# A change to a kernel

A Trainium2 kernel in Tile for eight cores. Each change is traced through the code before it is run; then its result is given, and at the end why.

## The inputs

From the reference program:

~~~python
kernel_name = 'mk_xattn_ffn_d1_seqx_r4_040e11'
~~~

The reference program's inputs, by name, type and shape, before any split over the cores:

~~~text
x: bfloat16 [128, 128, 256]
ctx_1024: bfloat16 [128, 128, 256]
L0_xattn_Wq: bfloat16 [256, 256]
L0_xattn_bq: bfloat16 [256]
L0_xattn_Wk: bfloat16 [256, 256]
L0_xattn_bk: bfloat16 [256]
L0_xattn_Wv: bfloat16 [256, 256]
L0_xattn_bv: bfloat16 [256]
L0_xattn_Wo: bfloat16 [256, 256]
L0_xattn_bo: bfloat16 [256]
L0_ffn_router_w: bfloat16 [32, 256]
L0_ffn_router_b: bfloat16 [32]
L0_ffn_weights1: bfloat16 [32, 256, 64]
L0_ffn_bias1: bfloat16 [32, 64]
L0_ffn_weights2: bfloat16 [32, 64, 256]
L0_ffn_bias2: bfloat16 [32, 256]
~~~

## The kernel

This version passes the check below.

~~~python
import numpy as np
import ml_dtypes
import concourse.bass as bass
import concourse.tile as tile
from concourse import mybir
from concourse.libnrt import PhysicalAddress
from concourse.replica_groups import get_dma_mask_from_physical, logical_to_physical_core_id
BF = mybir.dt.bfloat16
F32 = mybir.dt.float32
I32 = mybir.dt.int32
AF = mybir.ActivationFunctionType
ALU = mybir.AluOpType
AX = mybir.AxisListType
P = 128
T = 16
D = 256
E = 32
G = 4
PHASES = ((0, 12, 128), (12, 16, 64))
XROWS = 8192
ALLC = ("core_a", "core_b", "hbm")
def input_shard_spec():
    return {"x": (ALLC, None, None), "ctx_1024": (ALLC, None, None)}
def _np_bf(a):
    return np.ascontiguousarray(np.asarray(a, dtype=np.float32).astype(ml_dtypes.bfloat16))
def kernel(tc, ins, outs):
    nc = tc.nc
    out = outs[0]
    x, ctx = ins["x"], ins["ctx_1024"]
    ident_d = nc.inline_tensor(_np_bf(np.eye(P)), name="c_ident")
    tri_d = nc.inline_tensor(_np_bf(np.triu(np.ones((P, P)), 1)), name="c_tri")
    par = (np.arange(P) // 16) % 2
    mask_d = nc.inline_tensor(np.stack([par == 0, par == 1], 1).astype(np.float32), name="c_mask")
    sel = np.zeros((P, P), np.float32)
    sel[0] = 1
    sel[64] = 1
    sel_d = nc.inline_tensor(_np_bf(sel), name="c_sel")
    sel64 = np.zeros((P, P), np.float32)
    sel64[0, :64] = 1
    sel64[64, 64:] = 1
    sel64_d = nc.inline_tensor(_np_bf(sel64), name="c_sel64")
    eb = np.stack([np.arange(E) * 128, np.arange(E) * 64])
    ebase_d = nc.inline_tensor(np.tile(eb[None], (P, 1, 1)).astype(np.float32), name="c_ebase")
    with (
        tc.sbuf_pool(name="const", bufs=1) as ap,
        tc.sbuf_pool(name="wk", bufs=2) as wk,
        tc.psum_pool(name="psS", bufs=2) as psS,
        tc.psum_pool(name="psA", bufs=1) as psA,
        tc.psum_pool(name="psM", bufs=3) as psM,
    ):
        xs = [nc.dram_tensor("xs_scratch%d" % k, (XROWS, D), BF) for k in range(2)]
        ys = [nc.dram_tensor("ys_scratch%d" % k, (XROWS, D), BF) for k in range(2)]
        ident = ap.tile([P, P], BF, name="ident")
        tri = ap.tile([P, P], BF, name="tri")
        ones = ap.tile([P, P], BF, name="ones")
        selt = ap.tile([P, P], BF, name="selt")
        selt64 = ap.tile([P, P], BF, name="selt64")
        mask = ap.tile([P, 2], F32, name="mask")
        ebase = ap.tile([P, 2, E], F32, name="ebase")
        w1 = ap.tile([P, E, 2, 64], BF, name="w1")
        w2 = ap.tile([P, 16, D], BF, name="w2")
        b2p = ap.tile([P, 16, D], BF, name="b2p")
        b1t = ap.tile([P, 16], F32, name="b1t")
        b1b = ap.tile([P, 16], BF, name="b1b")
        x2 = ap.tile([P, T, D], BF, name="x2")
        destf = ap.tile([P, T], F32, name="destf")
        desti = ap.tile([P, T], I32, name="desti")
        land = [ap.tile([P, 7, G * D], BF, name="land%d" % g) for g in range(4)]
        x_sb = ap.tile([P, T, D], BF, name="x_sb")
        c_sb = ap.tile([P, T, D], BF, name="c_sb")
        zt = ap.tile([P, 4 * D], BF, name="zt")
        nc.sync.dma_start(ident[:], ident_d[:, :])
        wsb = {}
        for n in ("Wq", "Wk", "Wv", "Wo"):
            wsb[n] = ap.tile([P, 2, D], BF, name="w_" + n)
        def ldw(eng, n):
            eng.dma_start(wsb[n][:], ins["L0_xattn_" + n][:, :].rearrange("(k p) d -> p k d", p=P))
        def ldx(g, n=G):
            s = slice(g * G, g * G + n)
            nc.sync.dma_start(x_sb[:, s, :], x[s, :, :].rearrange("b p d -> p b d"))
        def ldc(g, n=G):
            s = slice(g * G, g * G + n)
            nc.scalar.dma_start(c_sb[:, s, :], ctx[s, :, :].rearrange("b p d -> p b d"))
        ldx(0)
        ldc(0)
        ldw(nc.sync, "Wq")
        ldw(nc.scalar, "Wk")
        ldw(nc.scalar, "Wv")
        rw_sb = ap.tile([E, D], BF, name="rw_sb")
        nc.scalar.dma_start(rw_sb[:], ins["L0_ffn_router_w"][:, :])
        cols = {}
        cbt = ap.tile([P, 4, 2], BF, name="cbt")
        cft = ap.tile([P, 4, 2], F32, name="cft")
        for k, n in enumerate(("bq", "bk", "bv", "bo")):
            nc.gpsimd.dma_start(cbt[:, k, :], ins["L0_xattn_" + n][:].rearrange("(k p) -> p k", p=P))
            cols[n] = cft[:, k, :]
        nc.gpsimd.dma_start(mask[:], mask_d[:, :])
        ldw(nc.sync, "Wo")
        bo_bc = ap.tile([P, D], BF, name="bo_bc")
        nc.sync.dma_start(bo_bc[:], ins["L0_xattn_bo"][:].partition_broadcast(P))
        ldx(1)
        ldc(1)
        ldx(2)
        ldc(2)
        ldx(3)
        ldc(3)
        rb_bc = ap.tile([P, E], BF, name="rb_bc")
        nc.sync.dma_start(rb_bc[:], ins["L0_ffn_router_b"][:].partition_broadcast(P))
        nc.gpsimd.dma_start(tri[:], tri_d[:, :])
        nc.gpsimd.dma_start(ebase[:], ebase_d[:, :, :])
        mh = ap.tile([P, T], F32, name="mh")
        nc.vector.memset(mh[:], -0.5)
        nc.vector.memset(ones[:], 1.0)
        nc.vector.memset(zt[:], 0.0)
        V = ap.tile([P, T, 16, 17], BF, name="V")
        nc.vector.memset(V[:, :, :, 16:17], 1.0)
        nc.gpsimd.memset(b2p[:], 0.0)
        R = ap.tile([P, T + 2, E], BF, name="R")
        nc.vector.memset(R[:], 0.0)
        def late_loads():
            for k, n in ((0, 8), (1, 4)):
                nc.sync.dma_start(
                    xs[k][0 : n * 512, :].rearrange("(q p f) d -> p q (f d)", p=P, f=4),
                    zt[:].unsqueeze(1).to_broadcast([P, n, 4 * D]),
                )
            nc.sync.dma_start(w1[:], ins["L0_ffn_weights1"][:, :, :].rearrange("e (p k) h -> p e k h", k=2))
            for q in range(2):
                nc.sync.dma_start(
                    w2[64 * q : 64 * q + 64, :, :],
                    ins["L0_ffn_weights2"][:, :, :].rearrange("(j q) h d -> q h j d", q=2)[q],
                )
                nc.sync.dma_start(
                    b2p[64 * q : 64 * q + 1, :, :],
                    ins["L0_ffn_bias2"][:, :].rearrange("(j q) d -> q j d", q=2)[q : q + 1],
                )
                nc.sync.dma_start(
                    b1b[64 * q : 64 * q + 64, :],
                    ins["L0_ffn_bias1"][:, :].rearrange("(j q) h -> q h j", q=2)[q],
                )
            nc.sync.dma_start(selt[:], sel_d[:, :])
            nc.sync.dma_start(selt64[:], sel64_d[:, :])
        wqT = ap.tile([P, 2, D], BF, name="wqT")
        wkT = ap.tile([P, 2, D], BF, name="wkT")
        wvT = ap.tile([P, 2, D], BF, name="wvT")
        woR = ap.tile([P, 2, D + E], BF, name="woR")
        rwT = ap.tile([P, 2, 2, E], BF, name="rwT")
        bop = ap.tile([P, D + E], BF, name="bop")
        bof = ap.tile([P, D + E], F32, name="bof")
        sel2 = ap.tile([P, P], BF, name="sel2")
        nc.gpsimd.memset(sel2[:], 0.0)
        nc.gpsimd.memset(sel2[0:1, :], 1.0)
        nc.gpsimd.memset(sel2[32:33, :], 1.0)
        nc.gpsimd.memset(bop[:], 0.0)
        rbf = ap.tile([P, E], F32, name="rbf")
        bqs = ap.tile([P, 2], F32, name="bqs")
        Z = ap.tile([P, T, E], F32, name="Z")
        mv1 = ap.tile([P, T, 2], F32, name="mv1")
        mv2 = ap.tile([P, T, 2], F32, name="mv2")
        rs1 = ap.tile([P, T], F32, name="rs1")
        sd1 = ap.tile([P, T], F32, name="sd1")
        nm1 = ap.tile([P, T], F32, name="nm1")
        rs2 = ap.tile([P, T], F32, name="rs2")
        sd2 = ap.tile([P, T], F32, name="sd2")
        nm2 = ap.tile([P, T], F32, name="nm2")
        M = ap.tile([P, T, E], BF, name="M")
        def mm(shape, dt):
            return psM.tile(shape, dt, name="mm")
        gb = [dict() for _ in range(4)]
        def ln1_stats(t):
            st = wk.tile([P, 6], F32, name="st")
            nc.vector.bn_stats(st[:], x_sb[:, t, :])
            nc.vector.bn_aggr(mv1[:, t, :], st[:])
        def ln1_a(g):
            ts = slice(g * G, g * G + G)
            ve = wk.tile([P, G], F32, name="ve1")
            nc.vector.tensor_scalar(ve[:], mv1[:, ts, 1], 1e-5, None, ALU.add)
            nc.gpsimd.tensor_tensor(rs1[:, ts], ve[:], mh[:, 0:G], ALU.pow)
        def ln1_b(g):
            ts = slice(g * G, g * G + G)
            eng = nc.vector if g < 2 else nc.gpsimd
            gb[g]["xn"] = wk.tile([P, G, D], BF, name="xn")
            for i in range(G):
                t = g * G + i
                eng.tensor_scalar(gb[g]["xn"][:, i, :], x_sb[:, t, :], mv1[:, t, 0:1], rs1[:, t : t + 1], ALU.subtract, ALU.mult)
        def ln1_c(g):
            ts = slice(g * G, g * G + G)
            nc.vector.scalar_tensor_tensor(sd1[:, ts], mv1[:, ts, 1], 1e-5, rs1[:, ts], ALU.add, ALU.mult)
        def tr(g, nm):
            src = gb[g]["xn"][:] if nm == "xnT" else c_sb[:, g * G : g * G + G, :]
            pt = mm([P, 2, G, P], BF)
            for dk in range(2):
                for i in range(G):
                    nc.tensor.transpose(pt[:, dk, i, :], src[:, i, dk * P : dk * P + P], ident[:])
            d = wk.tile([P, 2, G * P], BF, name=nm)
            nc.vector.tensor_copy(d[:], pt[:].rearrange("p k a b -> p k (a b)"))
            gb[g][nm] = d
        def qk(g, p):
            b = gb[g]
            if p == 0:
                b["qT"] = wk.tile([P, 2, 512], BF, name="qT")
                b["kT"] = [wk.tile([P, 2, 512], BF, name="kT%d" % q) for q in range(2)]
            pk = mm([P, 512], F32)
            for dk in range(2):
                nc.tensor.matmul(pk[:], wkT[:, dk, p * P : p * P + P], b["cT"][:, dk, :], start=dk == 0, stop=dk == 1)
            kk = wk.tile([P, 512], BF, name="kk")
            nc.scalar.activation(kk[:], pk[:], AF.Identity, bias=cols["bk"][:, p : p + 1])
            pq = mm([P, 512], F32)
            for dk in range(2):
                nc.tensor.matmul(pq[:], wqT[:, dk, p * P : p * P + P], b["xnT"][:, dk, :], start=dk == 0, stop=dk == 1)
            nc.scalar.activation(b["qT"][:, p, :], pq[:], AF.Identity, bias=bqs[:, p : p + 1])
            for q in range(2):
                nc.vector.tensor_scalar(b["kT"][q][:, p, :], kk[:], mask[:, q : q + 1], None, ALU.mult)
        def vz(g, a0):
            b = gb[g]
            pv = mm([P, 2, D], F32)
            for a in range(2):
                i = a0 * 2 + a
                for dk in range(2):
                    nc.tensor.matmul(pv[:, a, :], b["cT"][:, dk, i * P : i * P + P], wvT[:, dk, :], start=dk == 0, stop=dk == 1)
            t = g * G + a0 * 2
            nc.scalar.copy(V[:, t : t + 2, :, 0:16], pv[:].rearrange("p a (h e) -> p a h e", e=16))
        def zz(g):
            b = gb[g]
            ts = slice(g * G, g * G + G)
            pa = mm([P, G, E], F32)
            for i in range(G):
                for dk in range(2):
                    for hl in range(2):
                        nc.tensor.matmul(pa[:, i, :], b["xnT"][:, dk, i * P : i * P + P], rwT[:, dk, hl, :], start=dk + hl == 0, stop=dk + hl == 2)
            nc.vector.tensor_tensor(Z[:, ts, :], pa[:], sd1[:, ts].unsqueeze(2).to_broadcast([P, G, E]), ALU.mult)
        PTs = {}
        def scores(t, rr):
            g, i = divmod(t, G)
            b = gb[g]
            tk = slice(i * P, i * P + P)
            if rr == 0:
                PTs[t] = wk.tile([P, 4, 512], BF, name="PT", bufs=3)
            ps = psS.tile([P, 2, 512], F32, name="S")
            for pp in range(2):
                for q in range(2):
                    for r2 in range(2):
                        r = rr * 2 + r2
                        nc.tensor.matmul(
                            ps[:, r2, (pp * 2 + q) * P : (pp * 2 + q) * P + P],
                            b["kT"][q][32 * r : 32 * r + 32, pp, tk],
                            b["qT"][32 * r : 32 * r + 32, pp, tk],
                            start=True, stop=True, tile_position=(32 * r, 0),
                        )
            nc.scalar.activation(PTs[t][:, rr * 2 : rr * 2 + 2, :], ps[:], AF.Exp)
        atts = {}
        def avs(t):
            PT = PTs.pop(t)
            av = psA.tile([P, 16, 17], F32, name="av")
            for r in range(4):
                for pp in range(2):
                    for q in range(2):
                        h = 8 * pp + 2 * r + q
                        c0 = (pp * 2 + q) * P
                        nc.tensor.matmul(av[:, h, :], PT[:, r, c0 : c0 + P], V[:, t, h, :], start=True, stop=True)
            rec = wk.tile([P, 16], F32, name="rec")
            nc.vector.reciprocal(rec[:], av[:, :, 16])
            att = wk.tile([P, 16, 16], BF, name="att")
            nc.vector.tensor_tensor(att[:], av[:, :, 0:16], rec[:].unsqueeze(2).to_broadcast([P, 16, 16]), ALU.mult)
            atts[t] = att
        aTs = {}
        def o1(t):
            att = atts.pop(t)
            af = att[:].rearrange("p a b -> p (a b)")
            pt = mm([P, 2, P], BF)
            for dk in range(2):
                nc.tensor.transpose(pt[:, dk, :], af[:, dk * P : dk * P + P], ident[:])
            aT = wk.tile([P, 2, P], BF, name="aT")
            nc.vector.tensor_copy(aT[:], pt[:])
            aTs[t] = aT
        def o2(t):
            aT = aTs.pop(t)
            po = mm([P, D + E], F32)
            nc.tensor.matmul(po[:], sel2[:], bop[:], start=True, stop=False)
            for dk in range(2):
                nc.tensor.matmul(po[:], aT[:, dk, :], woR[:, dk, :], start=False, stop=False)
            nc.tensor.matmul(po[:, 0:D], ident[:], x_sb[:, t, :], start=False, stop=True)
            st2 = wk.tile([P, 6], F32, name="st2")
            nc.vector.bn_stats(st2[:], po[:, 0:D])
            nc.vector.bn_aggr(mv2[:, t, :], st2[:])
            nc.vector.tensor_tensor(Z[:, t, :], po[:, D : D + E], Z[:, t, :], ALU.add)
            nc.scalar.copy(x2[:, t, :], po[:, 0:D])
        def phase_of(g):
            for k, (a, b_, c) in enumerate(PHASES):
                if a <= g * G < b_:
                    return k
        def r1a(g):
            ts = slice(g * G, g * G + G)
            ve = wk.tile([P, G], F32, name="ve2")
            nc.vector.tensor_scalar(ve[:], mv2[:, ts, 1], 1e-5, None, ALU.add)
            nc.gpsimd.tensor_tensor(rs2[:, ts], ve[:], mh[:, 0:G], ALU.pow)
            gb[g]["xn2"] = wk.tile([P, G, D], BF, name="xn2")
            for i in range(G):
                t = g * G + i
                eng = nc.vector if g == 3 and i % 2 else nc.gpsimd
                eng.tensor_scalar(gb[g]["xn2"][:, i, :], x2[:, t, :], mv2[:, t, 0:1], rs2[:, t : t + 1], ALU.subtract, ALU.mult)
        def r1b(g):
            ts = slice(g * G, g * G + G)
            val = wk.tile([P, G, E], F32, name="val")
            nc.vector.tensor_tensor(val[:], Z[:, ts, :], rs2[:, ts].unsqueeze(2).to_broadcast([P, G, E]), ALU.mult)
            nc.vector.tensor_tensor(val[:], val[:], rbf[:].unsqueeze(1).to_broadcast([P, G, E]), ALU.add)
            mx = wk.tile([P, G], F32, name="mx")
            nc.vector.tensor_reduce(mx[:], val[:], AX.X, ALU.max)
            nc.vector.tensor_tensor(M[:, ts, :], val[:], mx[:].unsqueeze(2).to_broadcast([P, G, E]), ALU.is_ge)
        def r2a(g):
            ts = slice(g * G, g * G + G)
            k = phase_of(g)
            first = g * G == PHASES[k][0]
            prk = mm([P, G, E], F32)
            nc.tensor.matmul(prk[:], tri[:], M[:, ts, :], start=True, stop=False)
            for d in range(1, G):
                nc.tensor.matmul(prk[:, d:, :], ones[:], M[:, g * G : g * G + G - d, :], start=False, stop=first and d == G - 1)
            prev = range(PHASES[k][0] // G, g)
            for g0 in prev:
                nc.tensor.matmul(prk[:], ones[:], R[:, g0, :].unsqueeze(1).to_broadcast([P, G, E]), start=False, stop=g0 == prev[-1])
            rk = wk.tile([P, G, E], F32, name="rk")
            nc.vector.tensor_tensor(rk[:], prk[:], ebase[:, k, :].unsqueeze(1).to_broadcast([P, G, E]), ALU.add)
            nc.vector.tensor_tensor(rk[:], rk[:], M[:, ts, :], ALU.mult)
            nc.vector.tensor_reduce(destf[:, ts], rk[:], AX.X, ALU.add)
            nc.vector.tensor_scalar(desti[:, ts], destf[:, ts], 0.0, float(XROWS - 1), ALU.max, ALU.min)
        def r2b(g):
            b = gb[g]
            k = phase_of(g)
            for i in range(G):
                t = g * G + i
                sc = nc.gpsimd.indirect_dma_start(
                    out=xs[k][:, :], out_offset=bass.IndirectOffsetOnAxis(ap=desti[:, t : t + 1], axis=0),
                    in_=b["xn2"][:, i, :], in_offset=None,
                )
                tc.declare_no_dep(sc.ins, group="scat%d" % k, reason="rows are disjoint")
                tc.add_to_no_dep_group("scat%d" % k, sc.ins)
        def r2c(g):
            ts = slice(g * G, g * G + G)
            with nc.allow_low_precision("counts up to 4 are exact"):
                nc.vector.tensor_reduce(R[:, g, :], M[:, ts, :].rearrange("p t e -> p e t"), AX.X, ALU.add)
        mo = {}
        def m_load(k, ch):
            cap = PHASES[k][2]
            base = 0
            rows = slice(base + ch * 512, base + ch * 512 + 512)
            xe = wk.tile([P, 4, D], BF, name="xe", bufs=4)
            nc.sync.dma_start(xe[:], xs[k][rows, :].rearrange("(e s) d -> s e d", s=P))
            mo[k, ch] = [xe, rows]
        def m_tr(k, ch):
            xe = mo[k, ch][0]
            px = mm([P, 4, 2, P], BF)
            xr = xe[:].rearrange("p e (d k) -> p e k d", k=2)
            for e in range(4):
                for kk in range(2):
                    nc.tensor.transpose(px[:, e, kk, :], xr[:, e, kk, :], ident[:])
            xT = wk.tile([P, 4, 2, P], BF, name="xT")
            nc.vector.tensor_copy(xT[:], px[:])
            mo[k, ch][0] = xT
        def m_g1(k, ch):
            xT = mo[k, ch][0]
            if PHASES[k][2] == 128:
                ph = psA.tile([P, 2, P], F32, name="av")
                hs = wk.tile([P, 2, P], BF, name="hs")
                for jj in range(2):
                    for q in range(2):
                        e = 2 * jj + q
                        for kk in range(2):
                            nc.tensor.matmul(
                                ph[64 * q : 64 * q + 64, jj, :], w1[:, ch * 4 + e, kk, :], xT[:, e, kk, :],
                                start=kk == 0, stop=kk == 1, tile_position=(0, 64 * q),
                            )
                for jj in range(2):
                    j = ch * 2 + jj
                    nc.scalar.activation(hs[:, jj, :], ph[:, jj, :], AF.Relu, bias=b1t[:, j : j + 1])
            else:
                ph = psA.tile([P, 4, 64], F32, name="av")
                hs = wk.tile([P, 4, 64], BF, name="hs")
                for jj in range(4):
                    for q in range(2):
                        for kk in range(2):
                            nc.tensor.matmul(
                                ph[64 * q : 64 * q + 64, jj, :], w1[:, ch * 8 + 2 * jj + q, kk, :], xT[:, jj, kk, 64 * q : 64 * q + 64],
                                start=kk == 0, stop=kk == 1, tile_position=(0, 64 * q),
                            )
                for jj in range(4):
                    j = ch * 4 + jj
                    nc.scalar.activation(hs[:, jj, :], ph[:, jj, :], AF.Relu, bias=b1t[:, j : j + 1])
            mo[k, ch][0] = hs
        def m_g2(k, ch):
            hs, rows = mo.pop((k, ch))
            yt = wk.tile([P, 4, D], BF, name="yt")
            if PHASES[k][2] == 128:
                yv = yt[:].rearrange("p (j q) d -> p q j d", q=2)
                pyt = psS.tile([P, 2, 512], F32, name="S")
                pys = [pyt[:, q, :].rearrange("p (a d) -> p a d", d=D) for q in range(2)]
                for jj in range(2):
                    j = ch * 2 + jj
                    for st_ in range(2):
                        for q in range(2):
                            rs = slice(64 * q, 64 * q + 64)
                            lh = hs[rs, jj, :] if st_ == 0 else selt[rs, :]
                            rh = w2 if st_ == 0 else b2p
                            nc.tensor.matmul(pys[q][:, jj, :], lh, rh[rs, j, :], start=st_ == 0, stop=st_ == 1, tile_position=(64 * q, 0))
                nc.scalar.activation(yv[:, 0], pys[0], AF.Relu)
                nc.vector.tensor_scalar(yv[:, 1], pys[1], 0.0, None, ALU.max)
            else:
                pyt = psS.tile([P, 2, 512], F32, name="S")
                for hf in range(2):
                    py = pyt[:, hf, :].rearrange("p (a d) -> p a d", d=D)
                    for jj in range(2):
                        j = ch * 4 + hf * 2 + jj
                        for st_ in range(2):
                            for q in range(2):
                                rs = slice(64 * q, 64 * q + 64)
                                lh = hs[rs, hf * 2 + jj, :] if st_ == 0 else selt64[rs, rs]
                                rh = w2 if st_ == 0 else b2p
                                nc.tensor.matmul(py[rs, jj, :], lh, rh[rs, j, :], start=st_ == 0, stop=st_ == 1, tile_position=(64 * q, 64 * q))
                    if hf == 0:
                        nc.scalar.activation(yt[:, 0:2, :], py, AF.Relu)
                    else:
                        nc.vector.tensor_scalar(yt[:, 2:4, :], py, 0.0, None, ALU.max)
            nc.scalar.dma_start(ys[k][rows, :].rearrange("(e s) d -> s e d", s=P), yt[:])
        def gather(t):
            yg = wk.tile([P, D], BF, name="yg", bufs=4)
            nc.gpsimd.indirect_dma_start(
                out=yg[:], out_offset=None, in_=ys[phase_of(t // G)][:, :],
                in_offset=bass.IndirectOffsetOnAxis(ap=desti[:, t : t + 1], axis=0),
            )
            nc.vector.tensor_tensor(x2[:, t, :], yg[:], x2[:, t, :], ALU.add)
        def store0(g):
            nc.scalar.dma_start(
                out[g * G : g * G + G, :, :].rearrange("b p d -> p b d"), x2[:, g * G : g * G + G, :]
            )
        with tc.collective(replica_groups=[list(range(8))], shared_outs=[l[:] for l in land], sems=4) as cc:
            def send(g):
                for arm in tc.SwitchCoreId([mybir.EngineType.Pool, mybir.EngineType.SP], n=128):
                    r = arm.logical % 8
                    if r == 0:
                        if g == 0:
                            cc.wait_entry_barrier(synchronizes=[l[:] for l in land])
                        nc.sync.dma_start(
                            out[g * G : g * G + G, :, :].rearrange("b p d -> p b d"), x2[:, g * G : g * G + G, :]
                        )
                        cc.wait_inc(cc.sems[g], _expected(arm), acquire=[land[g][:]])
                        for rr in range(1, 8):
                            nc.sync.dma_start(
                                out[rr * T + g * G : rr * T + g * G + G, :, :].rearrange("b p d -> p b d"),
                                land[g][:, rr - 1, :].rearrange("p (b d) -> p b d", d=D),
                            )
                    else:
                        pa, mk = _target(arm)
                        cc.remote_dma(
                            land[g][:, r - 1, :], x2[:, g * G : g * G + G, :].rearrange("p b d -> p (b d)"),
                            remote_sem=cc.sems[g], pid=pa.pnc, routing_id=pa.rid, dma_engine_mask=mk,
                        )
            ctx_m = tc.manual_schedule()
            ctx_m.__enter__()
            for i in range(G):
                ln1_stats(i)
            ln1_a(0)
            def wtr(n, dst, sc):
                pt = mm([P, 2, D], BF)
                for dk in range(2):
                    for ok in range(2):
                        nc.tensor.transpose(pt[:, dk, ok * P : ok * P + P], wsb[n][:, ok, dk * P : dk * P + P], ident[:])
                nc.vector.tensor_scalar(dst, pt[:], sc, None, ALU.mult)
            tr(0, "cT")
            wtr("Wk", wkT[:], 1.0)
            ln1_b(0)
            wtr("Wq", wqT[:], 0.25)
            nc.vector.tensor_copy(cft[:], cbt[:])
            nc.vector.tensor_scalar(bqs[:], cols["bq"], 0.25, None, ALU.mult)
            tr(0, "xnT")
            qk(0, 0)
            qk(0, 1)
            wtr("Wv", wvT[:], 1.0)
            for i in range(G):
                ln1_stats(G + i)
            ln1_a(1)
            vz(0, 0)
            vz(0, 1)
            def prep_o():
                wtr("Wo", woR[:, :, 0:D], 1.0)
                rsum = ap.tile([E, 1], F32, name="rsum")
                nc.vector.tensor_reduce(rsum[:], rw_sb[:], AX.X, ALU.add)
                nc.vector.tensor_scalar(rsum[:], rsum[:], 1.0 / D, None, ALU.mult)
                rwc = ap.tile([E, D], F32, name="rwc")
                nc.vector.tensor_scalar(rwc[:], rw_sb[:], rsum[:], None, ALU.subtract)
                rwh = ap.tile([E, 2, D], BF, name="rwh")
                nc.vector.tensor_copy(rwh[:, 0, :], rwc[:])
                nc.vector.tensor_tensor(rwh[:, 1, :], rwc[:], rwh[:, 0, :], ALU.subtract)
                pt = mm([P, 2, 2, E], BF)
                for dk in range(2):
                    for hl in range(2):
                        nc.tensor.transpose(pt[:, dk, hl, :], rwh[:, hl, dk * P : dk * P + P], ident[0:E, 0:E])
                nc.vector.tensor_copy(rwT[:], pt[:])
                nc.vector.tensor_copy(rbf[:], rb_bc[:])
            def prep_o2():
                pm = mm([P, 2, E], F32)
                for dk in range(2):
                    for ok in range(2):
                        for hl in range(2):
                            nc.tensor.matmul(pm[:, dk, :], wsb["Wo"][:, ok, dk * P : dk * P + P], rwT[:, ok, hl, :], start=ok + hl == 0, stop=ok + hl == 2)
                nc.vector.tensor_copy(woR[:, :, D : D + E], pm[:])
                bvb = ap.tile([P, 2, P], BF, name="bvb")
                bob = ap.tile([P, 2, P], BF, name="bob")
                for k in range(2):
                    nc.vector.tensor_scalar(bvb[:, k, :], ones[:], cols["bv"][:, k : k + 1], None, ALU.mult)
                    nc.vector.tensor_scalar(bob[:, k, :], ones[:], cols["bo"][:, k : k + 1], None, ALU.mult)
                pb = mm([P, D + E], F32)
                for k in range(2):
                    nc.tensor.matmul(pb[:, 0:D], bvb[:, k, :], woR[:, k, 0:D], start=k == 0, stop=k == 1)
                for k in range(2):
                    nc.tensor.matmul(pb[:, D : D + E], bvb[:, k, :], woR[:, k, D : D + E], start=k == 0, stop=False)
                for k in range(2):
                    for hl in range(2):
                        nc.tensor.matmul(pb[:, D : D + E], bob[:, k, :], rwT[:, k, hl, :], start=False, stop=k + hl == 2)
                nc.vector.tensor_tensor(bof[:, 0:D], pb[:, 0:D], bo_bc[:], ALU.add)
                nc.vector.tensor_copy(bof[:, D : D + E], pb[:, D : D + E])
                nc.vector.tensor_copy(bop[0:1, :], bof[0:1, :])
                bl = ap.tile([P, D + E], BF, name="bl")
                nc.vector.tensor_copy(bl[32:33, :], bof[32:33, :])
                nc.vector.tensor_tensor(bop[32:33, :], bof[32:33, :], bl[32:33, :], ALU.subtract)
            F = {t: [] for t in range(T + 16)}
            F[0] += [lambda: ln1_c(0), lambda: ln1_b(1), prep_o]
            F[1] += [prep_o2, lambda: zz(0), late_loads]
            for g in range(3):
                n = g + 1
                F[g * G + 0] += [lambda n=n: ln1_c(n), lambda n=n: tr(n, "cT"), lambda n=n: tr(n, "xnT")]
                F[g * G + 1] += [lambda n=n: qk(n, 0)]
                F[g * G + 2] += [lambda n=n: qk(n, 1)]
                F[g * G + 3] += [lambda n=n: vz(n, 0), lambda n=n: vz(n, 1)]
                F[n * G + 1] += [lambda n=n: zz(n)]
                if g < 2:
                    for i in range(2):
                        F[g * G + i] += [lambda n=n, i=i: ln1_stats((n + 1) * G + 2 * i), lambda n=n, i=i: ln1_stats((n + 1) * G + 2 * i + 1)]
                    F[g * G + 1] += [lambda n=n: ln1_a(n + 1)]
                    F[g * G + 2] += [lambda n=n: ln1_b(n + 1)]
            for g in range(4):
                b = g * G + 6
                F[b] += [lambda g=g: r1a(g)]
                F[b + 1] += [lambda g=g: r1b(g)]
                F[b + 2] += [lambda g=g: r2a(g), lambda g=g: r2b(g), lambda g=g: r2c(g)]
            moeq = []
            def queue_moe(k):
                nch = E * PHASES[k][2] // 512
                for ch in range(nch + 3):
                    for dlt, f in ((3, m_g2), (2, m_g1), (1, m_tr), (0, m_load)):
                        c = ch - dlt
                        if 0 <= c < nch:
                            moeq.append(lambda f=f, k=k, c=c: f(k, c))
            nc.vector.tensor_copy(b1t[:], b1b[:]) if False else None
            for t in range(T + 6):
                if t < T:
                    scores(t, 0)
                if 1 <= t <= T:
                    avs(t - 1)
                if t < T:
                    scores(t, 1)
                if 3 <= t <= T + 2:
                    o2(t - 3)
                if 2 <= t <= T + 1:
                    o1(t - 2)
                for f in F[t]:
                    f()
                if t == 8:
                    nc.vector.tensor_copy(b1t[:], b1b[:])
                if t == T + 2:
                    queue_moe(0)
                    queue_moe(1)
                if t >= T + 2:
                    for _ in range(3):
                        moeq.pop(0)()
            while moeq:
                moeq.pop(0)()
            ctx_m.__exit__(None, None, None)
            for g in range(4):
                for i in range(G):
                    gather(g * G + i)
                send(g)
def _phys(arm, rank):
    base = arm.logical - arm.logical % 8
    return logical_to_physical_core_id(base + rank, arm.node_id_4, trn_type="TRN2")
def _target(arm):
    ph = _phys(arm, 0)
    return PhysicalAddress.from_phys(ph, node_id=arm.node_id_4), get_dma_mask_from_physical(arm.pa.phys, ph)
def _expected(arm):
    me = arm.pa.phys
    return sum(bin(get_dma_mask_from_physical(_phys(arm, rr), me)).count("1") for rr in range(1, 8))
~~~

## The check

Each version is built for the chip and then run in the instruction-level simulator with its race detector on. The run must end, and the outputs must be finite and agree with the reference within bounds. A version can fail by a data race, a semaphore race, a deadlock, NaN or inf, wrong values, a read of memory that it has not written, or a refusal by the build. The simulator fills memory that was never written with NaN and refuses most reads of bytes that still belong to an earlier tile. Tile gives a tile its slot at its first write; tiles of one tag take their slots in the order in which the code first writes them, while other ready work may be reordered; a deadlock over slots is found when the kernel is built.

## Change 1, to the kernel above

~~~diff
--- before.py
+++ after.py
@@ -1,3 +1,4 @@
+import contextlib
 import numpy as np
 import ml_dtypes
 import concourse.bass as bass
@@ -44,10 +45,11 @@
     with (
         tc.sbuf_pool(name="const", bufs=1) as ap,
         tc.sbuf_pool(name="wk", bufs=2) as wk,
-        tc.psum_pool(name="psS", bufs=2) as psS,
-        tc.psum_pool(name="psA", bufs=1) as psA,
-        tc.psum_pool(name="psM", bufs=3) as psM,
+        contextlib.ExitStack() as px_,
     ):
+        psS = px_.enter_context(tc.psum_pool(name="psS", bufs=2))
+        psA = px_.enter_context(tc.psum_pool(name="psA", bufs=1))
+        psM = px_.enter_context(tc.psum_pool(name="psM", bufs=3))
         xs = [nc.dram_tensor("xs_scratch%d" % k, (XROWS, D), BF) for k in range(2)]
         ys = [nc.dram_tensor("ys_scratch%d" % k, (XROWS, D), BF) for k in range(2)]
         ident = ap.tile([P, P], BF, name="ident")
@@ -191,10 +193,10 @@
             for dk in range(2):
                 for i in range(G):
                     nc.tensor.transpose(pt[:, dk, i, :], src[:, i, dk * P : dk * P + P], ident[:])
-            d = wk.tile([P, 2, G * P], BF, name=nm)
+            d = wk.tile([P, 2, G * P], BF, name=nm, bufs=3 if nm == "xnT" else 2)
             nc.vector.tensor_copy(d[:], pt[:].rearrange("p k a b -> p k (a b)"))
             gb[g][nm] = d
-        def qk(g, p):
+        def qk_mm(g, p):
             b = gb[g]
             if p == 0:
                 b["qT"] = wk.tile([P, 2, 512], BF, name="qT")
@@ -202,32 +204,31 @@
             pk = mm([P, 512], F32)
             for dk in range(2):
                 nc.tensor.matmul(pk[:], wkT[:, dk, p * P : p * P + P], b["cT"][:, dk, :], start=dk == 0, stop=dk == 1)
-            kk = wk.tile([P, 512], BF, name="kk")
-            nc.scalar.activation(kk[:], pk[:], AF.Identity, bias=cols["bk"][:, p : p + 1])
             pq = mm([P, 512], F32)
             for dk in range(2):
                 nc.tensor.matmul(pq[:], wqT[:, dk, p * P : p * P + P], b["xnT"][:, dk, :], start=dk == 0, stop=dk == 1)
-            nc.scalar.activation(b["qT"][:, p, :], pq[:], AF.Identity, bias=bqs[:, p : p + 1])
+            b["pk"], b["pq"] = pk, pq
+        def qk_act(g, p):
+            b = gb[g]
+            kk = wk.tile([P, 512], BF, name="kk")
+            nc.scalar.activation(kk[:], b["pk"][:], AF.Identity, bias=cols["bk"][:, p : p + 1])
+            nc.scalar.activation(b["qT"][:, p, :], b["pq"][:], AF.Identity, bias=bqs[:, p : p + 1])
+            b["kk"] = kk
+        def qk_dve(g, p):
+            b = gb[g]
             for q in range(2):
-                nc.vector.tensor_scalar(b["kT"][q][:, p, :], kk[:], mask[:, q : q + 1], None, ALU.mult)
-        def vz(g, a0):
+                nc.vector.tensor_scalar(b["kT"][q][:, p, :], b["kk"][:], mask[:, q : q + 1], None, ALU.mult)
+        def vz_mm(g, a0):
             b = gb[g]
             pv = mm([P, 2, D], F32)
             for a in range(2):
                 i = a0 * 2 + a
                 for dk in range(2):
                     nc.tensor.matmul(pv[:, a, :], b["cT"][:, dk, i * P : i * P + P], wvT[:, dk, :], start=dk == 0, stop=dk == 1)
+            b["pv%d" % a0] = pv
+        def vz_act(g, a0):
             t = g * G + a0 * 2
-            nc.scalar.copy(V[:, t : t + 2, :, 0:16], pv[:].rearrange("p a (h e) -> p a h e", e=16))
-        def zz(g):
-            b = gb[g]
-            ts = slice(g * G, g * G + G)
-            pa = mm([P, G, E], F32)
-            for i in range(G):
-                for dk in range(2):
-                    for hl in range(2):
-                        nc.tensor.matmul(pa[:, i, :], b["xnT"][:, dk, i * P : i * P + P], rwT[:, dk, hl, :], start=dk + hl == 0, stop=dk + hl == 2)
-            nc.vector.tensor_tensor(Z[:, ts, :], pa[:], sd1[:, ts].unsqueeze(2).to_broadcast([P, G, E]), ALU.mult)
+            nc.scalar.copy(V[:, t : t + 2, :, 0:16], gb[g]["pv%d" % a0][:].rearrange("p a (h e) -> p a h e", e=16))
         PTs = {}
         def scores(t, rr):
             g, i = divmod(t, G)
@@ -248,42 +249,60 @@
                         )
             nc.scalar.activation(PTs[t][:, rr * 2 : rr * 2 + 2, :], ps[:], AF.Exp)
         atts = {}
-        def avs(t):
+        avt = {}
+        def av_mm(t):
             PT = PTs.pop(t)
-            av = psA.tile([P, 16, 17], F32, name="av")
+            av = avt[t][0]
             for r in range(4):
                 for pp in range(2):
                     for q in range(2):
                         h = 8 * pp + 2 * r + q
                         c0 = (pp * 2 + q) * P
                         nc.tensor.matmul(av[:, h, :], PT[:, r, c0 : c0 + P], V[:, t, h, :], start=True, stop=True)
+        def av_dve(t):
+            av = avt[t][0]
             rec = wk.tile([P, 16], F32, name="rec")
             nc.vector.reciprocal(rec[:], av[:, :, 16])
             att = wk.tile([P, 16, 16], BF, name="att")
             nc.vector.tensor_tensor(att[:], av[:, :, 0:16], rec[:].unsqueeze(2).to_broadcast([P, 16, 16]), ALU.mult)
             atts[t] = att
         aTs = {}
-        def o1(t):
-            att = atts.pop(t)
-            af = att[:].rearrange("p a b -> p (a b)")
-            pt = mm([P, 2, P], BF)
+        def o1_mm(t, pt):
+            af = atts.pop(t)[:].rearrange("p a b -> p (a b)")
             for dk in range(2):
                 nc.tensor.transpose(pt[:, dk, :], af[:, dk * P : dk * P + P], ident[:])
+        def o1_dve(t, pt):
             aT = wk.tile([P, 2, P], BF, name="aT")
-            nc.vector.tensor_copy(aT[:], pt[:])
+            nc.vector.tensor_copy(aT[:], pt)
             aTs[t] = aT
-        def o2(t):
+        def a_tile(ta, to):
+            bank = psA.tile([P, 512], F32, name="av")
+            if ta is not None:
+                avt[ta] = (bank[:, 0:272].rearrange("p (h e) -> p h e", e=17),)
+            return bank[:, 384:512].bitcast(BF).rearrange("p (k c) -> p k c", c=P)
+        pos = {}
+        def o2_mm(t):
             aT = aTs.pop(t)
-            po = mm([P, D + E], F32)
-            nc.tensor.matmul(po[:], sel2[:], bop[:], start=True, stop=False)
+            g, i = divmod(t, G)
+            po = mm([P, 512], F32)
+            nc.tensor.matmul(po[:, 0 : D + E], sel2[:], bop[:], start=True, stop=False)
             for dk in range(2):
-                nc.tensor.matmul(po[:], aT[:, dk, :], woR[:, dk, :], start=False, stop=False)
+                nc.tensor.matmul(po[:, 0 : D + E], aT[:, dk, :], woR[:, dk, :], start=False, stop=False)
             nc.tensor.matmul(po[:, 0:D], ident[:], x_sb[:, t, :], start=False, stop=True)
+            for dk in range(2):
+                for hl in range(2):
+                    nc.tensor.matmul(po[:, 288:320], gb[g]["xnT"][:, dk, i * P : i * P + P], rwT[:, dk, hl, :], start=dk + hl == 0, stop=dk + hl == 2)
+            pos[t] = po
+        def o2_act(t):
+            nc.scalar.copy(x2[:, t, :], pos[t][:, 0:D])
+        def o2_dve(t):
+            po = pos.pop(t)
+            zt_ = wk.tile([P, E], F32, name="zt_")
+            nc.vector.tensor_copy(zt_[:], po[:, D : D + E])
+            nc.vector.scalar_tensor_tensor(Z[:, t, :], po[:, 288:320], sd1[:, t : t + 1], zt_[:], ALU.mult, ALU.add)
             st2 = wk.tile([P, 6], F32, name="st2")
-            nc.vector.bn_stats(st2[:], po[:, 0:D])
+            nc.vector.bn_stats(st2[:], x2[:, t, :])
             nc.vector.bn_aggr(mv2[:, t, :], st2[:])
-            nc.vector.tensor_tensor(Z[:, t, :], po[:, D : D + E], Z[:, t, :], ALU.add)
-            nc.scalar.copy(x2[:, t, :], po[:, 0:D])
         def phase_of(g):
             for k, (a, b_, c) in enumerate(PHASES):
                 if a <= g * G < b_:
@@ -310,15 +329,21 @@
             ts = slice(g * G, g * G + G)
             k = phase_of(g)
             first = g * G == PHASES[k][0]
-            prk = mm([P, G, E], F32)
-            nc.tensor.matmul(prk[:], tri[:], M[:, ts, :], start=True, stop=False)
+            prt = pos[g * G + 6] if g < 3 else mm([P, 512], F32)
+            prk = prt[:, 320 : 320 + G * E].rearrange("p (a b) -> p a b", b=E)
+            nc.tensor.matmul(prk, tri[:], M[:, ts, :], start=True, stop=False)
             for d in range(1, G):
                 nc.tensor.matmul(prk[:, d:, :], ones[:], M[:, g * G : g * G + G - d, :], start=False, stop=first and d == G - 1)
             prev = range(PHASES[k][0] // G, g)
             for g0 in prev:
-                nc.tensor.matmul(prk[:], ones[:], R[:, g0, :].unsqueeze(1).to_broadcast([P, G, E]), start=False, stop=g0 == prev[-1])
+                nc.tensor.matmul(prk, ones[:], R[:, g0, :].unsqueeze(1).to_broadcast([P, G, E]), start=False, stop=g0 == prev[-1])
+            gb[g]["prk"] = prk
+        def r2d(g):
+            ts = slice(g * G, g * G + G)
+            k = phase_of(g)
+            prk = gb[g]["prk"]
             rk = wk.tile([P, G, E], F32, name="rk")
-            nc.vector.tensor_tensor(rk[:], prk[:], ebase[:, k, :].unsqueeze(1).to_broadcast([P, G, E]), ALU.add)
+            nc.vector.tensor_tensor(rk[:], prk, ebase[:, k, :].unsqueeze(1).to_broadcast([P, G, E]), ALU.add)
             nc.vector.tensor_tensor(rk[:], rk[:], M[:, ts, :], ALU.mult)
             nc.vector.tensor_reduce(destf[:, ts], rk[:], AX.X, ALU.add)
             nc.vector.tensor_scalar(desti[:, ts], destf[:, ts], 0.0, float(XROWS - 1), ALU.max, ALU.min)
@@ -347,7 +372,7 @@
             mo[k, ch] = [xe, rows]
         def m_tr(k, ch):
             xe = mo[k, ch][0]
-            px = mm([P, 4, 2, P], BF)
+            px = psX.tile([P, 4, 2, P], BF, name="px")
             xr = xe[:].rearrange("p e (d k) -> p e k d", k=2)
             for e in range(4):
                 for kk in range(2):
@@ -358,8 +383,8 @@
         def m_g1(k, ch):
             xT = mo[k, ch][0]
             if PHASES[k][2] == 128:
-                ph = psA.tile([P, 2, P], F32, name="av")
-                hs = wk.tile([P, 2, P], BF, name="hs")
+                ph = psH.tile([P, 2, P], F32, name="ph")
+                hs = wk.tile([P, 2, P], BF, name="hs", bufs=3)
                 for jj in range(2):
                     for q in range(2):
                         e = 2 * jj + q
@@ -372,8 +397,8 @@
                     j = ch * 2 + jj
                     nc.scalar.activation(hs[:, jj, :], ph[:, jj, :], AF.Relu, bias=b1t[:, j : j + 1])
             else:
-                ph = psA.tile([P, 4, 64], F32, name="av")
-                hs = wk.tile([P, 4, 64], BF, name="hs")
+                ph = psH.tile([P, 4, 64], F32, name="ph")
+                hs = wk.tile([P, 4, 64], BF, name="hs64", bufs=3)
                 for jj in range(4):
                     for q in range(2):
                         for kk in range(2):
@@ -387,11 +412,9 @@
             mo[k, ch][0] = hs
         def m_g2(k, ch):
             hs, rows = mo.pop((k, ch))
-            yt = wk.tile([P, 4, D], BF, name="yt")
+            yt = [wk.tile([P, 2, D], BF, name="yt%d" % q) for q in range(2)]
+            py = [psY.tile([P, 2, D], F32, name="py") for _ in range(2)]
             if PHASES[k][2] == 128:
-                yv = yt[:].rearrange("p (j q) d -> p q j d", q=2)
-                pyt = psS.tile([P, 2, 512], F32, name="S")
-                pys = [pyt[:, q, :].rearrange("p (a d) -> p a d", d=D) for q in range(2)]
                 for jj in range(2):
                     j = ch * 2 + jj
                     for st_ in range(2):
@@ -399,13 +422,9 @@
                             rs = slice(64 * q, 64 * q + 64)
                             lh = hs[rs, jj, :] if st_ == 0 else selt[rs, :]
                             rh = w2 if st_ == 0 else b2p
-                            nc.tensor.matmul(pys[q][:, jj, :], lh, rh[rs, j, :], start=st_ == 0, stop=st_ == 1, tile_position=(64 * q, 0))
-                nc.scalar.activation(yv[:, 0], pys[0], AF.Relu)
-                nc.vector.tensor_scalar(yv[:, 1], pys[1], 0.0, None, ALU.max)
+                            nc.tensor.matmul(py[q][:, jj, :], lh, rh[rs, j, :], start=st_ == 0, stop=st_ == 1, tile_position=(64 * q, 0))
             else:
-                pyt = psS.tile([P, 2, 512], F32, name="S")
                 for hf in range(2):
-                    py = pyt[:, hf, :].rearrange("p (a d) -> p a d", d=D)
                     for jj in range(2):
                         j = ch * 4 + hf * 2 + jj
                         for st_ in range(2):
@@ -413,12 +432,13 @@
                                 rs = slice(64 * q, 64 * q + 64)
                                 lh = hs[rs, hf * 2 + jj, :] if st_ == 0 else selt64[rs, rs]
                                 rh = w2 if st_ == 0 else b2p
-                                nc.tensor.matmul(py[rs, jj, :], lh, rh[rs, j, :], start=st_ == 0, stop=st_ == 1, tile_position=(64 * q, 64 * q))
-                    if hf == 0:
-                        nc.scalar.activation(yt[:, 0:2, :], py, AF.Relu)
-                    else:
-                        nc.vector.tensor_scalar(yt[:, 2:4, :], py, 0.0, None, ALU.max)
-            nc.scalar.dma_start(ys[k][rows, :].rearrange("(e s) d -> s e d", s=P), yt[:])
+                                nc.tensor.matmul(py[hf][rs, jj, :], lh, rh[rs, j, :], start=st_ == 0, stop=st_ == 1, tile_position=(64 * q, 64 * q))
+            nc.scalar.activation(yt[0][:], py[0][:], AF.Relu)
+            nc.vector.tensor_scalar(yt[1][:], py[1][:], 0.0, None, ALU.max)
+            yd = ys[k][rows, :].rearrange("(e s) d -> s e d", s=P)
+            for q in range(2):
+                sl = slice(q, 4, 2) if PHASES[k][2] == 128 else slice(2 * q, 2 * q + 2)
+                (nc.scalar if q == 0 else nc.sync).dma_start(yd[:, sl, :], yt[q][:])
         def gather(t):
             yg = wk.tile([P, D], BF, name="yg", bufs=4)
             nc.gpsimd.indirect_dma_start(
@@ -470,14 +490,17 @@
             nc.vector.tensor_copy(cft[:], cbt[:])
             nc.vector.tensor_scalar(bqs[:], cols["bq"], 0.25, None, ALU.mult)
             tr(0, "xnT")
-            qk(0, 0)
-            qk(0, 1)
+            qk_mm(0, 0)
+            qk_act(0, 0)
+            qk_dve(0, 0)
+            qk_mm(0, 1)
+            qk_act(0, 1)
+            qk_dve(0, 1)
             wtr("Wv", wvT[:], 1.0)
             for i in range(G):
                 ln1_stats(G + i)
             ln1_a(1)
-            vz(0, 0)
-            vz(0, 1)
+            ln1_b(1)
             def prep_o():
                 wtr("Wo", woR[:, :, 0:D], 1.0)
                 rsum = ap.tile([E, 1], F32, name="rsum")
@@ -520,58 +543,89 @@
                 bl = ap.tile([P, D + E], BF, name="bl")
                 nc.vector.tensor_copy(bl[32:33, :], bof[32:33, :])
                 nc.vector.tensor_tensor(bop[32:33, :], bof[32:33, :], bl[32:33, :], ALU.subtract)
-            F = {t: [] for t in range(T + 16)}
-            F[0] += [lambda: ln1_c(0), lambda: ln1_b(1), prep_o]
-            F[1] += [prep_o2, lambda: zz(0), late_loads]
+            NS = T + 16
+            FP = {t: [] for t in range(-1, NS)}
+            FA = {t: [] for t in range(-1, NS)}
+            FD = {t: [] for t in range(-1, NS)}
+            FQ = {t: [] for t in range(-1, NS)}
+            FP[0] += [lambda: vz_mm(0, 0), lambda: vz_act(0, 0), lambda: vz_mm(0, 1), lambda: vz_act(0, 1)]
+            FD[0] += [lambda: ln1_c(0)]
             for g in range(3):
                 n = g + 1
-                F[g * G + 0] += [lambda n=n: ln1_c(n), lambda n=n: tr(n, "cT"), lambda n=n: tr(n, "xnT")]
-                F[g * G + 1] += [lambda n=n: qk(n, 0)]
-                F[g * G + 2] += [lambda n=n: qk(n, 1)]
-                F[g * G + 3] += [lambda n=n: vz(n, 0), lambda n=n: vz(n, 1)]
-                F[n * G + 1] += [lambda n=n: zz(n)]
-                if g < 2:
-                    for i in range(2):
-                        F[g * G + i] += [lambda n=n, i=i: ln1_stats((n + 1) * G + 2 * i), lambda n=n, i=i: ln1_stats((n + 1) * G + 2 * i + 1)]
-                    F[g * G + 1] += [lambda n=n: ln1_a(n + 1)]
-                    F[g * G + 2] += [lambda n=n: ln1_b(n + 1)]
+                s0 = g * G
+                FP[s0 + 0] += [lambda n=n: tr(n, "cT"), lambda n=n: tr(n, "xnT")]
+                FP[s0 + 1] += [lambda n=n: qk_mm(n, 0)]
+                FA[s0 + 2] += [lambda n=n: qk_act(n, 0)]
+                FD[s0 + 2] += [lambda n=n: qk_dve(n, 0)]
+                FP[s0 + 2] += [lambda n=n: qk_mm(n, 1)]
+                FA[s0 + 3] += [lambda n=n: qk_act(n, 1)]
+                FD[s0 + 3] += [lambda n=n: qk_dve(n, 1)]
+                FP[s0 + 3] += [lambda n=n: vz_mm(n, 0), lambda n=n: vz_mm(n, 1)]
+                FA[s0 + 4] += [lambda n=n: vz_act(n, 0), lambda n=n: vz_act(n, 1)]
+                FD[s0 + 1] += [lambda n=n: ln1_c(n)]
+            for i in range(4):
+                FD[i // 2].append(lambda i=i: ln1_stats(8 + i))
+                FD[2 + i].append(lambda i=i: ln1_stats(12 + i))
+            FD[1].append(lambda: ln1_a(2))
+            FQ[2].append(lambda: ln1_b(2))
+            FD[5].append(lambda: ln1_a(3))
+            FQ[6].append(lambda: ln1_b(3))
+            FP[0].append(prep_o)
+            FP[1].insert(0, prep_o2)
+            FD[1].append(late_loads)
+            FD[8].append(lambda: nc.vector.tensor_copy(b1t[:], b1b[:]))
             for g in range(4):
-                b = g * G + 6
-                F[b] += [lambda g=g: r1a(g)]
-                F[b + 1] += [lambda g=g: r1b(g)]
-                F[b + 2] += [lambda g=g: r2a(g), lambda g=g: r2b(g), lambda g=g: r2c(g)]
-            moeq = []
-            def queue_moe(k):
-                nch = E * PHASES[k][2] // 512
-                for ch in range(nch + 3):
-                    for dlt, f in ((3, m_g2), (2, m_g1), (1, m_tr), (0, m_load)):
-                        c = ch - dlt
-                        if 0 <= c < nch:
-                            moeq.append(lambda f=f, k=k, c=c: f(k, c))
-            nc.vector.tensor_copy(b1t[:], b1b[:]) if False else None
+                b = g * G + 7
+                FD[b].append(lambda g=g: r1a(g))
+                FD[b + 1].append(lambda g=g: r1b(g))
+                FP[b + 2].append(lambda g=g: r2a(g))
+                FD[b + 2] += [lambda g=g: r2d(g), lambda g=g: r2c(g)]
+                FQ[b + 2].append(lambda g=g: r2b(g))
             for t in range(T + 6):
                 if t < T:
                     scores(t, 0)
-                if 1 <= t <= T:
-                    avs(t - 1)
+                for f in FA[t]:
+                    f()
+                ta = t - 1 if 1 <= t <= T else None
+                to = t - 2 if 2 <= t <= T + 1 else None
+                if ta is not None or to is not None:
+                    pt = a_tile(ta, to)
+                if ta is not None:
+                    av_mm(ta)
+                if to is not None:
+                    o1_mm(to, pt)
                 if t < T:
                     scores(t, 1)
+                if ta is not None:
+                    av_dve(ta)
+                if to is not None:
+                    o1_dve(to, pt)
+                if 4 <= t <= T + 3:
+                    o2_dve(t - 4)
                 if 3 <= t <= T + 2:
-                    o2(t - 3)
-                if 2 <= t <= T + 1:
-                    o1(t - 2)
-                for f in F[t]:
+                    o2_mm(t - 3)
+                    o2_act(t - 3)
+                for f in FP[t]:
                     f()
-                if t == 8:
-                    nc.vector.tensor_copy(b1t[:], b1b[:])
-                if t == T + 2:
-                    queue_moe(0)
-                    queue_moe(1)
-                if t >= T + 2:
-                    for _ in range(3):
-                        moeq.pop(0)()
-            while moeq:
-                moeq.pop(0)()
+                for f in FD[t]:
+                    f()
+                for f in FQ[t]:
+                    f()
+            px_.close()
+            psX = px_.enter_context(tc.psum_pool(name="psX", bufs=2))
+            psH = px_.enter_context(tc.psum_pool(name="psH", bufs=2))
+            psY = px_.enter_context(tc.psum_pool(name="psY", bufs=4))
+            seq = [(0, c) for c in range(8)] + [(1, c) for c in range(4)]
+            n = len(seq)
+            for c in range(n + 4):
+                if c < n:
+                    m_load(*seq[c])
+                if 1 <= c <= n:
+                    m_tr(*seq[c - 1])
+                if 2 <= c <= n + 1:
+                    m_g1(*seq[c - 2])
+                if 4 <= c <= n + 3:
+                    m_g2(*seq[c - 4])
             ctx_m.__exit__(None, None, None)
             for g in range(4):
                 for i in range(G):
~~~

### Trace

1. Hunks in order.
   - `contextlib` is imported, and the three PSUM pools move into `px_`.
   - Tag `xnT` gets 3 slots.
   - `qk` splits into `qk_mm`, `qk_act` and `qk_dve`; `vz` splits into `vz_mm` and `vz_act`; `zz` goes.
   - `avs` and `o1` split and share one `av` bank through `a_tile`.
   - `o2` splits; the router product goes to `po[:, 288:320]`, `bn_stats` reads `x2`, and tile `zt_` is new.
   - `r2a` writes `prk` into columns 320:448 of `pos[g*G+6]`; `r2d` reads it.
   - The MoE part uses pools `psX`, `psH`, `psY`, with `hs`/`hs64` at 3 slots, `yt0`/`yt1`, and two stores on two queues.
   - The schedule becomes the tables `FP`, `FA`, `FD`, `FQ`; the PSUM pools are closed and replaced before the MoE loop.

2. PSUM space. First stage: `psS` is 2 slots of 4096 B = 4 banks, `psA` 1, `psM` 3, total 8. After `px_.close()`: `psX` 2 slots of 4*2*128*2 = 2048 B, `psH` 2, `psY` 4 slots of 2*256*4 = 2048 B, total 8 again. The 8 banks of the Trainium skill's PSUM page are filled exactly, never exceeded.

3. SBUF space is near the limit, so it is added up in bytes per partition.
   - Const: five 256 B squares 1280; `mask`+`ebase` 288; `w1`,`w2`,`b2p` 24576; `b1t`,`b1b` 96; `x2` 8192; `destf`,`desti` 128; `land` 57344; `x_sb`,`c_sb` 16384; `zt` 2048; weights 4096; `rw_sb`,`cbt`,`cft`,`bo_bc`,`rb_bc`,`mh` 1216; `V` 8704; `R` 1152; three transposed weights 3072; `woR` to `bqs` 3552; `Z` 2048; `mv`, `rs`, `sd`, `nm` 640; `M` 1024; preparation tiles 3680. Sum 139520.
   - Wk: `st`,`ve1` 128; `xn` 4096; `cT` 4096; `xnT` 6144; `qT` 4096; `kT` 8192; `kk` 2048; `PT` 12288; `rec`,`att`,`aT` 2176; `zt_`,`st2`,`ve2` 384; `xn2` 4096; `val`,`mx`,`rk` 2112; `xe` 8192; `xT` 4096; `hs`,`hs64` 3072; `yt0`,`yt1` 4096; `yg` 2048. Sum 71360.
   - Total 210880. The SBUF page of the Trainium skill gives about 208 KiB usable. The margin is about 1,900 B; it fits, narrowly.

4. Can the three `mm` slots lock up? It is enough that each new tile finds its old slot's readers earlier in program order.
   - Step 1: `prep_o2` uses two tiles at once, then `pk`,`pq` stay live. Step 2: `FA[2]` reads them before `qk_mm(1,1)` takes new ones.
   - Step 3: `FA[3]` frees those; `po0`, `pv0`, `pv1` are live, 3 of 3.
   - Step 4: `vz_act` frees both `pv`, `o2_dve(0)` precedes `o2_mm(1)`, then two `tr` tiles are evacuated at once.
   - Step 9: `o2_dve(5)`, `o2_mm(6)`, then `pk`,`pq` for group 3; `r2a(0)` borrows `po6` and takes no slot.
   - Step 17: `po14` alone. Step 21: `r2a(3)` takes a fresh tile.
   
   Every wait points backward, so the borrowing is what keeps the count at three.

5. Does `pos[g * G + 6]` exist at `r2a`? `r2a(g)` sits in `FP[4g+9]`; `o2_mm(t-3)` at that step is t = 4g+6, issued before `FP`. For g=2 this is t=14 at step 17. `pos.pop` follows in `o2_dve` one step later, and `r2d` ran in `FD[4g+9]`. The key is present.

6. Written bits in the `po` bank. The order is: accumulate 0:288, finish at 0:256, `start` on 288:320, then `start` on 320:448. The later starts clear the bank's bits, not its data, and no matmul returns to an earlier column group. The sums stay. Groups with `dk + hl == 0` start only once. ACT's copy of `po[:, 0:D]` lies in the same bank as the later `prk` writes; it is one tile, and Tile orders accesses of two engines to one bank within a tensor.

7. The `av` bank. `av` occupies 0:272; `pt` occupies 384:512 as 256 bf16 values starting at byte 1536. Matmuls there are all single start/stop, and the transposes overwrite aligned pairs. `o1_mm(to)` needs `att`, made in the previous step from the previous bank, so one slot makes no cycle. At t=1 `pt` is neither written nor read; at t=17 only `pt` is used. `av_dve` follows `o1_mm` in code and shares the tensor, so no collision is left unordered.

8. Operands of `o2_dve`. `scalar_tensor_tensor` takes `po[:, 288:320]` from PSUM and `zt_` from SBUF: one PSUM tensor input, which is legal. `sd1` group n is written in `FD` steps 0, 1, 5, 9; first uses come at steps 4, 8, 12, 16. `x2[:, t]` is written by `o2_act` one step before `bn_stats`. The statistics now come from bf16-rounded values, a small shift in `rs2`, which scales `Z` before the router bias. A near tie could turn; the printed lines do not settle it, but the effect is small.

9. Lifetimes. `xnT(g)` is last read by `o2_mm(4g+3)` at step 4g+6; with 3 slots its reuser `tr(g+3)` is at step 4g+8. `cT(g)` ends with `vz_mm` at step 4g-1, or step 0 before `tr(1,...)`. `qT(2)` is first written at step 6 and `qT(0)` is last read at step 3. `V[4n]` is written in `FA[4n]`, read at step 4n+1. `kT(n)` is complete in `FD[4n-1]`, read at 4n. `ln1_a(3)` is in `FD[5]` after `ln1_stats(15)`; `ln1_b(3)` in `FQ[6]` precedes `tr(3)` at 8.

10. Routing order. `r1a(g)` at 4g+7 follows `o2_dve(4g+3)` of that step. `r1b` is at 4g+8, `r2a`/`r2d`/`r2c`/`r2b` at 4g+9, ending at step 21, the last of `range(T + 6)`. `R` of earlier groups is written four steps before use.

11. MoE loop. At c, `m_g1(c-2)` writes `hs` while c-3 and c-4 are live: three slots, and c-5 was read in the prior trip. `xT` has c-1 and c-2 live in two slots. `psY` takes two per chunk. In the 128 case the two row tiles write different tiles `py[0]`, `py[1]`, thus different banks; in the 64 case they share a bank but different partition halves, hence different quadrants. Stores: `slice(q, 4, 2)` gives experts 0,2 and 1,3, matching e = 2*jj+q; `slice(2*q, 2*q+2)` matches `hf`. The `nc.sync` store of chunk c-4 waits for work whose loads were already queued, so it closes no ring with `m_load`.

12. Pool replacement. All PSUM readers, `r2d(3)` last, are written before `px_.close()`. The old banks are handed to new tiles by Tile's pool machinery, whose lines are not printed. `psX`, `psH`, `psY` are locals of `kernel`, bound before the first `m_tr`.

13. Weighing. No failure was reached. The riskiest new access is `prk` inside `pos[g*G+6]`; `o2_mm(t - 3)` ahead of the `FP` loop closes it. What is left is the SBUF margin of about 2 KiB, the mid-schedule pool exchange and the rounded statistics. The forecast is a pass.

Verdict before the run: it passes the check (chance of passing: 77 in 100).

### Result

The version passed the check.

## Why change 1 passed

A near version deadlocked:

~~~text
concourse.bass_interp.DeadlockException: Deadlock detected!
Tile mm_682 (needed by I-683, InstMatmult from kernel.py::227) is waiting for a slot of tag 'mm' (without tag= or offset=, a tile's tag is its name) of pool 'psM' (bufs=3); all of that tag's slots are held by mm_597, mm_667, mm_677.
If the tiles on a line above must be live at the same time, raise bufs= for their tag or give some of them another tag.
Core 0, ins I-684, InstMatmult from kernel.py::227 deadlocked waiting for instruction I-683, InstMatmult from kernel.py::227 to start in instruction I-684
[cut]
~~~

From that version to this one (the hunks that bear on the fault; 3 others are left out):

~~~diff
--- before.py
+++ after.py
@@ -548,19 +549,18 @@
             FD = {t: [] for t in range(-1, NS)}
             FQ = {t: [] for t in range(-1, NS)}
-            FP[0] += [lambda: vz_mm(0, 0), lambda: vz_mm(0, 1)]
-            vz_first = True
-            FD[0] += [lambda: ln1_b(1), lambda: ln1_c(0)]
+            FP[0] += [lambda: vz_mm(0, 0), lambda: vz_act(0, 0), lambda: vz_mm(0, 1), lambda: vz_act(0, 1)]
+            FD[0] += [lambda: ln1_c(0)]
             for g in range(3):
                 n = g + 1
                 s0 = g * G
-                FP[s0 + 0 + (g == 0)] += [lambda n=n: tr(n, "cT"), lambda n=n: tr(n, "xnT")]
-                FP[s0 + 1 + (g == 0)] += [lambda n=n: qk_mm(n, 0)]
-                FA[s0 + 2 + (g == 0)] += [lambda n=n: qk_act(n, 0)]
-                FD[s0 + 2 + (g == 0)] += [lambda n=n: qk_dve(n, 0)]
-                FP[s0 + 2 + (g == 0)] += [lambda n=n: qk_mm(n, 1)]
-                FA[s0 + 3 + (g == 0)] += [lambda n=n: qk_act(n, 1)]
-                FD[s0 + 3 + (g == 0)] += [lambda n=n: qk_dve(n, 1)]
-                FP[s0 + 3 + (g == 0)] += [lambda n=n: vz_mm(n, 0), lambda n=n: vz_mm(n, 1)]
-                FA[s0 + 4 + (g == 0)] += [lambda n=n: vz_act(n, 0), lambda n=n: vz_act(n, 1)]
+                FP[s0 + 0] += [lambda n=n: tr(n, "cT"), lambda n=n: tr(n, "xnT")]
+                FP[s0 + 1] += [lambda n=n: qk_mm(n, 0)]
+                FA[s0 + 2] += [lambda n=n: qk_act(n, 0)]
+                FD[s0 + 2] += [lambda n=n: qk_dve(n, 0)]
+                FP[s0 + 2] += [lambda n=n: qk_mm(n, 1)]
+                FA[s0 + 3] += [lambda n=n: qk_act(n, 1)]
+                FD[s0 + 3] += [lambda n=n: qk_dve(n, 1)]
+                FP[s0 + 3] += [lambda n=n: vz_mm(n, 0), lambda n=n: vz_mm(n, 1)]
+                FA[s0 + 4] += [lambda n=n: vz_act(n, 0), lambda n=n: vz_act(n, 1)]
                 FD[s0 + 1] += [lambda n=n: ln1_c(n)]
             for i in range(4):
@@ -575,11 +575,9 @@
             FD[1].append(late_loads)
             FD[8].append(lambda: nc.vector.tensor_copy(b1t[:], b1b[:]))
-            for t in range(T):
-                FD[t + 4].append(lambda t=t: o2_dve(t))
             for g in range(4):
                 b = g * G + 7
                 FD[b].append(lambda g=g: r1a(g))
                 FD[b + 1].append(lambda g=g: r1b(g))
-                FP[b + 1].append(lambda g=g: r2a(g))
+                FP[b + 2].append(lambda g=g: r2a(g))
                 FD[b + 2] += [lambda g=g: r2d(g), lambda g=g: r2c(g)]
                 FQ[b + 2].append(lambda g=g: r2b(g))
@@ -606,4 +601,6 @@
                 if to is not None:
                     o1_dve(to, pt)
+                if 4 <= t <= T + 3:
+                    o2_dve(t - 4)
                 if 3 <= t <= T + 2:
                     o2_mm(t - 3)
~~~

The tightest place is the three slots of `mm`. At step 3 `FA[3]` has freed the `pk`/`pq` pair of `qk_mm(1, 1)`, so po0, pv0 and pv1 fill the pool exactly. At step 4 `vz_act` in `FA[4]` frees both pv tiles, and `o2_dve(t - 4)`, now ahead of `o2_mm(t - 3)`, frees po0 before po1 is taken.

The near version ran `FP` before the `o2_dve` entries of `FD`, and `(g == 0)` pushed `vz_mm(1, ...)` to step 4. There po0 and po1 were both live, pv0 took the third slot and pv1 found none; po0's release stood later in `FD[4]`, and pv0's in `FA[5]`. The message fits: counted from the diff, line 227 is the `vz_mm` matmul. mm_667 plus one tile, eight matmuls and one copy gives mm_677; one tile and four matmuls more gives mm_682. Hence mm_597, mm_667, mm_677 and mm_682 are very likely po0, po1, pv0 and pv1.

The earlier `o2_dve` alone does not suffice by this count (not run): with the shift kept, `tr(2, "cT")` needs a fourth slot at step 4.

Deciding rule, from the message: a tile waits until a holder of its tag is released. In this schedule the release must not stand, on its engine, behind work that needs the waiting tile's matmul or what stands after it on PE.

On a chip. No chip run of this version is shown, and a pass in the simulator leaves that open.

The trace in hindsight. Step 4 decided it: it walks the live `mm` tiles and names both `vz_act` freeing the pv tiles and `o2_dve(0)` preceding `o2_mm(1)`, the order the near version lacked. One detail in it is false: "`prep_o2` uses two tiles at once"; pm is copied into `woR` before pb is taken, so one is live at a time. The byte total recounts to 210880.

Step 12 rested on the unprinted pool exchange, and step 8 left the rounding of the statistics open. The pass settles the SBUF fit and, in the simulator and for these inputs, the exchange and the effect of the rounding.

To carry over. When a change splits matmuls from the copies that empty their PSUM tiles under a manual schedule, count the live tiles of each tag at every step in issue order, and check that each release is issued before the allocation that needs its slot.
